# A change to a kernel

A Trainium2 kernel in raw Bass. Each change is traced through the code before it is run; then its result is given, and at the end why.

## The inputs

The reference program's inputs, by name, type and shape:

~~~text
x: float32 [128, 32, 512]
cond_128: float32 [128, 128]
fside_S_0: float32 [32]
L0_cond_W0: float32 [128, 128]
L0_cond_b0: float32 [128]
L0_cond_W1: float32 [128, 128]
L0_cond_b1: float32 [128]
L0_cond_W2: float32 [128, 8]
L0_cond_b2: float32 [8]
L0_cond_weight: float32 [8, 32, 32, 1]
L0_cond_bias_k: float32 [8, 32]
L0_attn_Wq: float32 [512, 512]
L0_attn_Wk: float32 [512, 128]
L0_attn_Wv: float32 [512, 128]
L0_attn_Wo: float32 [512, 512]
L0_cond2_weight: float32 [32, 8, 9]
L0_cond2_c_weight: float32 [32, 128]
L0_ffn_base_W: float32 [512, 512]
L0_ffn_base_b: float32 [512]
L0_ffn_router_W: float32 [15, 512]
L0_ffn_router_b: float32 [15]
L0_ffn_A: float32 [8, 16, 512]
L0_ffn_B: float32 [8, 512, 16]
L0_ffn_expert_map: int32 [15]
~~~

## The kernel

This version passes the check below. Parts that the changes do not touch are left out, as marked.

~~~python
from contextlib import ExitStack
import numpy as np
import concourse.bass as bass
from concourse import mybir
F32 = mybir.dt.float32
F32R = mybir.dt.float32r
BF16 = mybir.dt.bfloat16
I32 = mybir.dt.int32
ALU = mybir.AluOpType
ACT = mybir.ActivationFunctionType
AX = mybir.AxisListType
P = 128
B = 128
S = 32
D = 512
NB = P // S
G = B // NB
HD = 16
HALF = HD // 2
NKV = 8
NQ = 4
HK = NKV // 2
KC = D // P
PH = 4
TAPS = 9
PAD = 4
SHIFTS = 3
CG = 8
NE = 8
RANK = 16
NR = 2 * NE - 1
NAR = 144
# ... lines 33 to 36 left out
C_ID = 0
# ... lines 38 to 41 left out
C_SIN = C_COS + HD
C_E = C_SIN + HD
C_N = C_E + NE
def constants():
# ... lines 46 to 50 left out
    for b in range(NB):
        c[r, C_KV + HK * b + (r // HD + 2 * (b % 2)) % HK] = 1
    c[r, C_SEQ + r // S] = 1
    inv = (np.float32(1) / np.float32(10000.0) ** (np.arange(0, HD, 2, dtype=np.float32) / np.float32(HD))).astype(np.float32)
# ... lines 55 to 57 left out
    c[:, C_E:C_N] = np.arange(NE)
# ... lines 59 to 61 left out
def peeled(t, n):
    return isinstance(t, int) and t == n
def wait(eng, sem, count):
    if not isinstance(count, int) or count > 0:
        eng.wait_ge(sem, count)
def build(nc, x, cond, fside, cW0, cb0, cW1, cb1, cW2, cb2, cweight, cbias, Wq, Wk, Wv, Wo,
          convw, convc, baseW, baseb, routerW, routerb, loraA, loraB, emap, const, out):
    with ExitStack() as ctx:
        def sb(name, shape, dt=F32):
            return ctx.enter_context(nc.sbuf_tensor(name, shape, dt))
        def sem(name):
            return ctx.enter_context(nc.semaphore(name))
        cst = sb("cst", [P, C_N])
        ident = cst[:, C_ID:C_ID + P]
# ... lines 76 to 81 left out
        wo_hi = sb("wo_hi", [P, NQ, D], F32R)
        wo_lo = sb("wo_lo", [P, NQ, D], F32R)
        ffn_hi = sb("ffn_hi", [P, PH, D + NAR], F32R)
        ffn_lo = sb("ffn_lo", [P, PH, D + NAR], F32R)
        base_hi, ar_hi = ffn_hi[:, :, 0:D], ffn_hi[:, :, D:D + NAR]
        base_lo, ar_lo = ffn_lo[:, :, 0:D], ffn_lo[:, :, D:D + NAR]
# ... lines 88 to 90 left out
        mixb = sb("mixb", [P, B * S])
        scratch = sb("scratch", [P, B * S])
        convW = sb("convW", [SHIFTS * S, S // CG, PH, CG])
        biasT = sb("biasT", [P, B])
        basebB = sb("basebB", [P, D])
        routerbB = sb("routerbB", [P, NR])
        emapB = sb("emapB", [P, NR], I32)
        emapF = sb("emapF", [P, NR])
        expert = sb("expert", [P, NE, NR])
        raw = sb("raw", [P, 4096 + 3 * D])
# ... lines 101 to 108 stand in the diff
        raw2 = sb("raw2", [P, 4 * D])
        rawo = raw2[:, :].rearrange("p (g n) -> p g n", g=NQ)
        x1c = raw2[:, D:2 * D].rearrange("p (j n) -> p j n", j=PH)
        x1b = raw2[:, 2 * D:3 * D].rearrange("p (j n) -> p j n", j=PH)
        outS = raw2[:, 3 * D:4 * D]
        raw3 = sb("raw3", [P, 4 * D])
        rawbase = raw3[:, :].rearrange("p (j n) -> p j n", j=PH)
# ... lines 116 to 150 left out
        cvR = sb("cvR", [S, PH, SHIFTS, CG, PH])
        warm = sb("warm", [P, 1])
        zero = sb("zero", [P, 1])
# ... lines 154 to 160 left out
        qT = qk_t[:, 0:D].rearrange("p (b g q) -> p b g q", b=NB, g=NQ)
        kT = qk_t[:, D:2 * D].rearrange("p (b k m) -> p b k m", b=NB, k=HK)
        vS = sb("vS", [P, P])
        vB = sb("vB", [P, NB, 2, 2 * HD])
        mx = sb("mx", [P, NB * NKV])
        sm = sb("sm", [P, NB * NKV])
        rz = sb("rz", [P, NB * NKV])
        oT_hi = sb("oT_hi", [P, NQ, NB, S], F32R)
        oT_lo = sb("oT_lo", [P, NQ, NB, S], F32R)
        x1p = sb("x1p", [P, PH, P + 2])
        x1 = x1p[:, :, 1:P + 1]
# ... lines 172 to 174 left out
        arS = sb("arS", [P, NAR])
        lg = sb("lg", [P, NR])
        ex = sb("ex", [P, NR])
# ... lines 178 to 181 left out
        rest = sb("rest", [P, NR])
        sel = sb("sel", [P, NR])
        selE = sb("selE", [P, NE, NR])
        we = sb("we", [P, NE])
        hw = sb("hw", [P, NE, RANK])
        hwT_hi = sb("hwT_hi", [P, P], F32R)
        hwT_lo = sb("hwT_lo", [P, P], F32R)
        mixb_dram = nc.dram_tensor("mixb_dram", [B, S], F32, kind="Internal").ap()
        v_dram = nc.dram_tensor("v_dram", [P, P], F32, kind="Internal").ap()
        x1_dram = nc.dram_tensor("x1_dram", [NB * PH, CG * PH, P + 2], F32, kind="Internal").ap()
        mixw_dram = nc.dram_tensor("mixw_dram", [B, S, S], F32, kind="Internal").ap()
        bank = [ctx.enter_context(nc.psum_tensor(f"bank{i}", [P, 512], F32)) for i in range(0)]
        ps = ctx.enter_context(nc.psum_tensor("ps", [P, 8, 512], F32))
        names = ("const cond cc fside cW0 cW1 cW2 cb0 cb1 cb2 cbias cw cwL wq0 wq1 wq2 wq3 wkv wo base A B R convw basebB "
                 "routerbB emap").split()
        ld = {n: sem("ld_" + n) for n in names}
        cT_ps, cT_sb, cc_ps, cc_sb = sem("cT_ps"), sem("cT_sb"), sem("cc_ps"), sem("cc_sb")
        mixb_in2, wq_lo_pool, pads_sb, q_ps = sem("mixb_in2"), sem("wq_lo_pool"), sem("pads_sb"), sem("q_ps")
        h1_ps, h1_sb, h2_ps, h2_sb = sem("h1_ps"), sem("h1_sb"), sem("h2_ps"), sem("h2_sb")
        lg_ps, aM, aE, aZ, att_sb = sem("lg_ps"), sem("aM"), sem("aE"), sem("aZ"), sem("att_sb")
        attT_ps, attT_sb = sem("attT_ps"), sem("attT_sb")
        aggb_ps, aggb_sb = sem("aggb_ps"), sem("aggb_sb")
        aggb_dram, mixb_in = sem("aggb_dram"), sem("mixb_in")
        cwI_sb, cvR_sb, cv_ps = sem("cwI_sb"), sem("cvR_sb"), sem("cv_ps")
        warm_sb, aggw_ps, aggw_act, aggw_dve = sem("warm_sb"), sem("aggw_ps"), sem("aggw_act"), sem("aggw_dve")
        mixw_zero, mixw_out1, mixw_out, mixw0_sb = sem("mixw_zero"), sem("mixw_out1"), sem("mixw_out"), sem("mixw0_sb")
        mixw_in2, mixw_in = sem("mixw_in2"), sem("mixw_in")
        cwB_sb, cwR_ps, attE0, weighed_sb, mix0_sb = sem("cwB_sb"), sem("cwR_ps"), sem("attE0"), sem("weighed_sb"), sem("mix0_sb")
        biasR_sb, ones_sb, mixb0_ps, mixb0_sb = sem("biasR_sb"), sem("ones_sb"), sem("mixb0_ps"), sem("mixb0_sb")
        baseT_ps, arT_ps, loraT_ps = sem("baseT_ps"), sem("arT_ps"), sem("loraT_ps")
# ... lines 212 to 218 stand in the diff
        qkv_ps, rope_t, qk_sb = sem("qkv_ps"), sem("rope_t"), sem("qk_sb")
        vS_sb, v_out, vB_in = sem("vS_sb"), sem("v_out"), sem("vB_in")
        qT_ps, kT_ps, qT_sb, kT_sb = sem("qT_ps"), sem("kT_ps"), sem("qT_sb"), sem("kT_sb")
        s_ps, mx_sb, sx_sb, p_sb = sem("s_ps"), sem("mx_sb"), sem("sx_sb"), sem("p_sb")
        sm_sb, rz_sb, pn0_sb, pn_sb = sem("sm_sb"), sem("rz_sb"), sem("pn0_sb"), sem("pn_sb")
        pT_ps, pT_sb, o_ps = sem("pT_ps"), sem("pT_sb"), sem("o_ps")
        oT_hi_sb, oT_hi_dve, oT_lo_sb = sem("oT_hi_sb"), sem("oT_hi_dve"), sem("oT_lo_sb")
        wo_ps, x1_sb, x1b_sb, x1c_sb = sem("wo_ps"), sem("x1_sb"), sem("x1b_sb"), sem("x1c_sb")
        z_ps, zs_sb, z_hi_sb, z_lo_sb = sem("z_ps"), sem("zs_sb"), sem("z_hi_sb"), sem("z_lo_sb")
        convW_sb, fsideR_sb = sem("convW_sb"), sem("fsideR_sb")
        ar_ps, ar_sb, lg_sb, top_sb = sem("ar_ps"), sem("ar_sb"), sem("lg_sb"), sem("top_sb")
        ex_sb, top2_sb, rest_sb, sel_sb, selE_sb = sem("ex_sb"), sem("top2_sb"), sem("rest_sb"), sem("sel_sb"), sem("selE_sb")
        we_sb, hw_sb, hwT_ps, hwT_hi_sb, hwT_lo_sb = sem("we_sb"), sem("hw_sb"), sem("hwT_ps"), sem("hwT_hi_sb"), sem("hwT_lo_sb")
        ffn_ps, last_ps, last_sb, out_sb = sem("ffn_ps"), sem("last_ps"), sem("last_sb"), sem("out_sb")
# ... lines 233 to 236 left out
        def load_mixw(eng, lo, hi, done):
            for b in range(NB):
                eng.dma_start(mixw[S * b:S * (b + 1), lo:hi, b, :],
                              mixw_dram.rearrange("(g b) i o -> b i g o", b=NB)[b, :, lo:hi, :]).then_inc(done, 16)
        def iterate(eng, steps):
            for t in range(-1, 4):
                steps(t)
            with eng.Fori(4, G - 1) as t:
                steps(t)
# ... lines 246 to 252 stand in the diff
            return w[:, :, :, :].rearrange("p g (b a) q -> p a g b q", a=2)[:, a, :, :, :]
        def value_bank(a, t):
            if peeled(t, G - 1):
                return (4, 0)[a]
            return (4, 7)[a]
        def heads_ps(a, t):
            return ps[:, value_bank(a, t), 0:2 * P].rearrange("p (b g q) -> p g b q", b=NB // 2, g=NQ)
        block = ctx.enter_context(nc.Block())
        @block.sync
        def _(sp):
# ... lines 263 to 268 left out
            sp.dma_start(ccS[:, :], convc).then_inc(ld["cc"], 16)
            sp.dma_start(fsideS[:, :], fside.rearrange("(a o) -> a o", a=1)).then_inc(ld["fside"], 16)
            sp.wait_ge(ld["cW1"], 16)
            sp.wait_ge(ld["cb1"], 16)
            sp.dma_start(xm[:, :], group(x_g, 0)).then_inc(xm_in, 16)
            for c in range(KC):
# ... lines 275 to 296 stand in the diff
            def load_values(u):
                sp.wait_ge(v_out, 16 * (u + 1))
                for k in range(HK):
                    at = HD * (k % 2)
                    sp.dma_start(vB[S * k:S * (k + 1), :, :, at:at + HD].rearrange("m b h d -> m (b h) d"),
                                 v_dram.rearrange("(m b) (h k d) -> k m (b h) d", b=NB, h=2, d=HD)[k]).then_inc(vB_in, 16)
            sp.wait_ge(pads_sb, 1)
            store_values(0)
            load_values(0)
# ... lines 306 to 317 stand in the diff
            def load_bias(u):
                sp.dma_start(mixb[:, bass.ds(u * P, P)],
                             mixb_dram.rearrange("(g b) s -> g (b s)", b=NB)[bass.ds(u, 1), :].rearrange("a n -> (a n)")
                             .partition_broadcast(P)).then_inc(mixb_in2, 16)
            def steps(t):
                if live(t + 2) and not peeled(t, 0):
                    sp.wait_ge(y_ps, t + 2)
                    sp.dma_start(xm[:, :], group(x_g, t + 2)).then_inc(xm_in, 16)
                if peeled(t, G - 1):
                    load_values(t)
                if live(t - 1):
                    sp.wait_ge(x1_out, 16 * t)
                    for s in range(SHIFTS):
                        sp.dma_start(xc[S * s:S * (s + 1), :, :],
# ... lines 332 to 337 stand in the diff
                    store_output(t)
                if live(t + 1):
                    store_values(t + 1)
                if live(t):
                    sp.wait_ge(x1_sb, t + 1)
                    sp.dma_start(x1_dram.rearrange("q (i j) n -> (q i) j n", j=PH), x1p[:, :, :]).then_inc(x1_out, 16)
# ... lines 344 to 355 left out
        def _(pe):
# ... lines 357 to 367 left out
            nc.tensor.transpose(ps[:, 0, 0:P], condS[:, :], ident).then_inc(cT_ps, 1)
# ... lines 369 to 375 left out
            for h in range(2):
                last = mm(ps[:, 6, h * P:(h + 1) * P], cwB[:, h, :, :].rearrange("p b i -> p (b i)"), ident,
# ... lines 378 to 386 left out
            nc.tensor.transpose(ps[0:2 * S, 0, 0:P], attP[:, :, :].rearrange("p h k -> p (h k)"), ident).then_inc(attT_ps, 1)
# ... lines 388 to 397 left out
                    rows = slice(S * h, S * h + NCOND)
                    mm(ps[:, 6 + h, :], attT[rows, :], cwI[rows, :, :].rearrange("k i o -> k (i o)"),
                       start=True, stop=True).then_inc(aggw_ps, 1)
            def keep_warm(products):
                for _ in range(products):
                    mm(ps[:, 0, :], wo_hi[:, 0, 0:P], wo_hi[:, 1, :], start=True, stop=True)
# ... lines 404 to 411 stand in the diff
                                                   ident)
                    last.then_inc(baseT_ps, 1)
            def prepare_ar():
                pe.wait_ge(ld["A"], 16)
                pe.wait_ge(ld["R"], 16)
                pe.wait_ge(aggw_act, 1)
                pe.wait_ge(aggw_dve, 1)
                for j in range(PH):
                    at = ps[:, 6 + j // 2, :].rearrange("p (c n) -> p c n", c=2)[:, j % 2, :]
                    nc.tensor.transpose(at[:, 0:P], rawA.rearrange("o (p j) -> o j p", j=PH)[:, j, :], ident)
                    last = nc.tensor.transpose(at[:, P:P + NR],
                                               rawR[0:NR, :].rearrange("o (p j) -> o j p", j=PH)[:, j, :],
                                               cst[0:NR, C_ID:C_ID + NR])
                    if j % 2:
                        last.then_inc(arT_ps, 1)
            def prepare_conv():
                pe.wait_ge(cvR_sb, 1)
                for j in range(PH):
                    nc.tensor.transpose(ps[0:SHIFTS * S, 3, j * S:(j + 1) * S],
                                        cvR[:, j, :, :, :].rearrange("o s i a -> o (s i a)"),
                                        cst[0:S, C_ID:C_ID + S])
                pe.wait_ge(fsideR_sb, 1)
                pe.wait_ge(ones_sb, 1)
                mm(ps[:, 3, P:P + B], ccT[:, :, :, :].rearrange("p g j o -> p (g j o)"), condT[:, :], start=True, stop=False)
# ... lines 436 to 445 stand in the diff
                wait(pe, out_sb, u - 3)
                for c in range(KC):
                    last = mm(ps[:, 2, c * P:(c + 1) * P], xm[:, c * P:(c + 1) * P],
                              mixw[:, bass.ds(u, 1), :, :].rearrange("p a b o -> p (a b o)"),
                              start=True, stop=True)
                last.then_inc(y_ps, 1)
# ... lines 452 to 492 left out
            def project(u):
                pe.wait_ge(oT_hi_sb, u + 1)
                pe.wait_ge(oT_hi_dve, u + 1)
                wait(pe, x1_sb, u)
                for n, (a, b) in enumerate(((oT_hi, wo_hi), (oT_hi, wo_lo), (oT_lo, wo_hi))):
                    if n == 2:
                        pe.wait_ge(oT_lo_sb, u + 1)
                    for g in range(NQ):
                        last = mm(ps[:, 3, :], a[:, g, :, :].rearrange("p b q -> p (b q)"), b[:, g, :],
                                  start=(n == 0 and g == 0), stop=(n == 2 and g == NQ - 1))
                last.then_inc(wo_ps, 1)
            def transpose_qk(t):
# ... lines 505 to 507 left out
                nc.tensor.transpose(ps[:, 5, 0:P], qk[:, D:D + P], ident).then_inc(kT_ps, 1)
                for g in range(NQ):
                    last = nc.tensor.transpose(ps[:, 4, g * P:(g + 1) * P], qk[:, g * P:(g + 1) * P], ident)
                last.then_inc(qT_ps, 1)
            def feed_forward(u):
# ... lines 513 to 516 left out
                for n, (a, b) in enumerate(terms):
                    last = mm(ps[:, 7, 0:D - BASE6 + NAR], a, b[:, BASE6:D + NAR], start=(n == 0), stop=(n == len(terms) - 1))
# ... lines 519 to 524 left out
            def last_feed_forward():
# ... lines 526 to 528 left out
                for n, (a, b) in enumerate(high):
                    mm(ps[:, 7, 0:NAR], a, b[:, D:D + NAR], start=(n == 0), stop=False)
                pe.wait_ge(z_lo_sb, G)
                for n, (a, b) in enumerate(low):
                    last = mm(ps[:, 7, 0:NAR], a, b[:, D:D + NAR], start=False, stop=(n == PH - 1))
# ... lines 534 to 559 left out
            def transpose_z(u):
                pe.wait_ge(zs_sb, u + 1)
                for b in range(NB):
                    last = nc.tensor.transpose(ps[:, 3 if peeled(u, G - 1) else 7, b * P:(b + 1) * P], zs[:, b * P:(b + 1) * P], ident)
                last.then_inc(zT_ps, 1)
            def transpose_p(t):
# ... lines 566 to 569 left out
                for b in range(NB):
                    for h in range(2):
                        at = 2 * (b % 2) + h
                        last = nc.tensor.transpose(ps[:, 2 + 2 * (b // 2), at * P:(at + 1) * P],
                                                   pr[:, (NB * h + b) * P:(NB * h + b + 1) * P], ident)
                    if b % 2:
                        last.then_inc(pT_ps, 1)
            def values(t):
# ... lines 578 to 585 stand in the diff
                for b in range(NB):
                    for h in range(2):
                        for r in range(2):
                            rows = slice(2 * S * r, 2 * S * (r + 1))
                            to = S * (2 * h + (r + b) % 2)
                            last = mm(ps[to:to + S, value_bank(b % 2, t), b // 2 * P:(b // 2 + 1) * P],
                                      vB[rows, b, h, :], prT[rows, 2 * b + h, :], start=True, stop=True)
                last.then_inc(o_ps, 1)
            def transpose_hw(u):
# ... lines 595 to 606 stand in the diff
                    transpose_z(t - 2)
                if peeled(t, G + 1):
                    lora(t - 3)
                if peeled(t, -1):
                    pe.wait_ge(mixw0_sb, 1)
                if peeled(t, 3):
                    pe.wait_ge(mixw_in, 16 * NB)
                if peeled(t, 0):
                    pe.wait_ge(mixw_in2, 16 * NB)
                if live(t + 1):
                    mix(t + 1)
                if peeled(t, -1):
                    first_bias()
                    mixing_weights()
                if peeled(t, 2):
# ... lines 622 to 629 stand in the diff
                    last_feed_forward()
                if live(t + 1):
                    queries(t + 1)
                    keys_values(t + 1)
                if peeled(t, -1):
                    prepare_conv()
                if peeled(t, 0):
                    pe.wait_ge(convW_sb, 1)
                if peeled(t, G - 1):
                    pe.wait_ge(sx_sb, 2 * G)
# ... lines 640 to 648 stand in the diff
                    keep_warm(4)
                    conv(t - 1)
                if live(t - 2):
                    transpose_hw(t - 2)
                if peeled(t, G + 1):
                    keep_warm(2)
                    last_lora()
                if live(t - 1) and not peeled(t, G):
                    conv(t - 1)
                if live(t) and not peeled(t, G - 1):
                    values(t)
                if live(t - 2) and not (isinstance(t, int) and t >= G - 1):
                    lora(t - 2)
                if peeled(t, 0):
                    pe.wait_ge(wo_hi_sb, NQ)
                    pe.wait_ge(wo_lo_sb, NQ)
                if live(t):
                    project(t)
                if peeled(t, G - 1):
                    lora(t - 2)
            iterate(pe, steps)
        @block.scalar
        def _(act):
# ... lines 672 to 694 left out
            for c in range(KC):
                act.wait_ge(ld[f"wq{c}"], 16)
                copy(wqkv_hi[:, c, 0:D].rearrange("p (g k d) -> p g k d", g=NQ, k=NKV),
                     rawq[:, c, :].rearrange("p (k g d) -> p g k d", k=NKV, g=NQ)).then_inc(wqkv_hi_sb, 1)
            def prepare_kv():
                act.wait_ge(ld["wkv"], 32)
                copy(wqkv_hi[:, :, D:D + 2 * P], rawkv).then_inc(wqkv_hi_sb, 1)
# ... lines 702 to 707 stand in the diff
                act.wait_ge(mixw_zero, 1)
                act.wait_ge(mixw_out1, 16)
                load_mixw(act, 1, 4, mixw_in2)
            def prepare_wo(heads):
                act.wait_ge(ld["wo"], 16 * NKV)
                for g in heads:
                    copy(wo_hi[:, g, :].rearrange("p (j n) -> p j n", j=PH),
                         rawo[:, g, :].rearrange("p (n j) -> p j n", j=PH)).then_inc(wo_hi_sb, 1)
            def prepare_base(phases):
                for j in phases:
                    act.wait_ge(baseT_ps, j + 1)
                    copy(base_hi[:, j, :], ps[:, base_bank(j), :]).then_inc(base_hi_sb, 1)
# ... lines 720 to 722 left out
            def prepare_ar():
                for h in range(2):
                    act.wait_ge(arT_ps, h + 1)
                    act.wait_ge(pads_sb, 1)
                    copy(ar_hi[:, 2 * h:2 * h + 2, 0:P + NR],
                         ps[:, 6 + h, :].rearrange("p (c n) -> p c n", c=2)[:, :, 0:P + NR]).then_inc(ar_hi_sb, 1)
            def exponentials(t, h):
                act.wait_ge(sx_sb, 2 * t + 1 + h)
                nc.scalar.activation(pr[:, D * h:D * (h + 1)], sx[:, D * h:D * (h + 1)], ACT.Exp, scale=HD ** -0.5).then_inc(p_sb, 1)
            def keep_values():
                for b in range(NB):
                    rows = slice(S * b, S * (b + 1))
                    if b % 2 == 0:
                        copy(vS[rows, :], ps[rows, 1, P:2 * P])
                        continue
                    pairs, pairs_ps = (w.rearrange("p (h r d) -> p r h d", h=2, r=2) for w in (vS[rows, :], ps[rows, 1, P:2 * P]))
                    for r in range(2):
                        last = copy(pairs[:, r, :, :], pairs_ps[:, 1 - r, :, :])
                last.then_inc(vS_sb, 1)
            def transposed_p(t, h):
                act.wait_ge(pT_ps, 2 * t + 1 + h)
                copy(prT[:, 4 * h:4 * h + 4, :].rearrange("p k n -> p (k n)"), ps[:, 2 + 2 * h, :]).then_inc(pT_sb, 1)
            def high_hwT(t):
                act.wait_ge(hwT_ps, t - 1)
                copy(hwT_hi[:, :], ps[:, 7, 0:P]).then_inc(hwT_hi_sb, 1)
            def next_y_hi(u):
# ... lines 749 to 771 stand in the diff
                    exponentials(t, 0)
                if live(t - 2):
                    act.wait_ge(ar_ps, t - 1)
                    at = 0 if peeled(t, G + 1) else D - BASE6
                    copy(arS[:, :], ps[:, 7, at:at + NAR]).then_inc(ar_sb, 1)
                if live(t):
                    exponentials(t, 1)
                if live(t - 2):
# ... lines 780 to 788 stand in the diff
                    transposed_p(t, 1)
                if live(t - 2) and not peeled(t, G - 1):
                    high_hwT(t)
                if live(t) and not peeled(t, G - 1):
                    transposed_p(t, 1)
                if live(t):
                    act.wait_ge(o_ps, t + 1)
# ... lines 796 to 803 stand in the diff
            iterate(act, steps)
# ... lines 805 to 812 stand in the diff
                                      ).then_inc(cwI_sb, 1)
            pool.wait_ge(cwI_sb, 2)
            nc.gpsimd.memset(ones8, 1.0).then_inc(ones_sb, 1)
# ... lines 816 to 827 stand in the diff
                nc.gpsimd.tensor_tensor(wqkv_lo[:, c, 0:D].rearrange("p (g k d) -> p g k d", g=NQ, k=NKV),
                                        rawq[:, c, :].rearrange("p (k g d) -> p g k d", k=NKV, g=NQ),
                                        wqkv_hi[:, c, 0:D].rearrange("p (g k d) -> p g k d", g=NQ, k=NKV).bitcast(F32),
                                        ALU.subtract).then_inc(wq_lo_pool, 1)
            pool.wait_ge(ld["wkv"], 32)
            pool.wait_ge(wqkv_hi_sb, KC + 1)
            nc.gpsimd.tensor_tensor(wqkv_lo[:, :, D:D + 2 * P], rawkv, wqkv_hi[:, :, D:D + 2 * P].bitcast(F32),
                                    ALU.subtract).then_inc(wq_lo_pool, 1)
            def prepare_wo(heads):
                for g in heads:
                    pool.wait_ge(wo_hi_sb, g + 1)
                    nc.gpsimd.tensor_tensor(wo_lo[:, g, :].rearrange("p (j n) -> p j n", j=PH),
                                            rawo[:, g, :].rearrange("p (n j) -> p j n", j=PH),
                                            wo_hi[:, g, :].rearrange("p (j n) -> p j n", j=PH).bitcast(F32),
                                            ALU.subtract).then_inc(wo_lo_sb, 1)
            def first_half(t):
                p3 = pr[:, 0:D].rearrange("p (h m) -> p h m", m=S)
                pool.wait_ge(rz_sb, 2 * t + 1)
                nc.gpsimd.tensor_tensor(p3, p3, rz[:, 0:16].unsqueeze(2).broadcast_to([P, 16, S]), ALU.mult).then_inc(pn0_sb, 1)
            def steps(t):
                if live(t + 1) and not peeled(t, -1):
# ... lines 849 to 855 stand in the diff
                if peeled(t, 0):
                    prepare_wo((2, 3))
                if live(t + 1) and not peeled(t, -1):
                    pool.wait_ge(rope_t, 2 * (t + 2))
                    nc.gpsimd.tensor_tensor(qk[:, :], t1, t2[:, :], ALU.add).then_inc(qk_sb, 1)
                if live(t - 1):
                    wait(pool, out_sb, t - 1)
                    pool.wait_ge(x1c_sb, t)
                    if peeled(t, 1):
                        pool.wait_ge(pads_sb, 1)
                    nc.gpsimd.tensor_tensor(x1b, x1c, zero[:, :].unsqueeze(2).broadcast_to([P, PH, P]), ALU.add).then_inc(x1b_sb, 1)
                if live(t):
                    pool.wait_ge(x1_sb, t + 1)
# ... lines 869 to 874 left out
        def _(dve):
# ... lines 876 to 882 left out
            for h in range(2):
                v.memset(query16[h * P // 2 + S:(h + 1) * P // 2, :], 0.0)
                rows = slice(h * P // 2, h * P // 2 + S)
                v.tensor_copy(query16[rows, :].rearrange("p (g q) -> p g q", q=S),
                              cst[rows, C_ID + h * P // 2:C_ID + h * P // 2 + S].unsqueeze(1).broadcast_to([S, NQ, S]))
# ... lines 888 to 927 left out
            def prepare_q(c):
                dve.wait_ge(ld[f"wq{c}"], 16)
                dve.wait_ge(wqkv_hi_sb, c + 1)
                minus(wqkv_lo[:, c, 0:D].rearrange("p (g k d) -> p g k d", g=NQ, k=NKV),
                      rawq[:, c, :].rearrange("p (k g d) -> p g k d", k=NKV, g=NQ),
                      wqkv_hi[:, c, 0:D].rearrange("p (g k d) -> p g k d", g=NQ, k=NKV)).then_inc(wqkv_lo_sb, 1)
            def first_y_lo():
                dve.wait_ge(y_hi_sb, 1)
                minus(y_lo[:, :], ys[:, :], y_hi[:, :]).then_inc(y_lo_sb, 1)
            def keep_mixing_weights():
                dve.wait_ge(aggw_ps, 2)
                v.tensor_copy(aggS[:, S // 2:S, :].rearrange("p i o -> p (i o)"), ps[:, 7, :]).then_inc(aggw_dve, 1)
            def order_taps():
                dve.wait_ge(ld["convw"], 16)
                dve.wait_ge(cvZ_sb, 1)
                taps = cvS[:, :].rearrange("o (i k) -> o i k", i=CG)
                for j in range(PH):
                    for s in range(SHIFTS):
                        at = PH * s - j
                        lo, hi = max(0, -at), min(PH, TAPS - at)
                        last = v.tensor_copy(cvR[:, j, s, :, lo:hi], taps[:, :, at + lo:at + hi])
# ... lines 949 to 952 left out
            def prepare_conv():
                dve.wait_ge(cv_ps, 1)
                v.tensor_copy(biasT[:, :], ps[:, 3, P:P + B])
                v.tensor_copy(convW[:, :, :, :], ps[0:SHIFTS * S, 3, 0:PH * S].rearrange("p (j g o) -> p g j o", j=PH, o=CG)
                              ).then_inc(convW_sb, 1)
            def prepare_base(phases):
# ... lines 959 to 964 stand in the diff
                dve.wait_ge(emapF_sb, 1)
                v.tensor_tensor(selE[:, :, :], emapF[:, :].unsqueeze(1).broadcast_to([P, NE, NR]),
                                cst[:, C_E:C_E + NE].unsqueeze(2).broadcast_to([P, NE, NR]), ALU.is_equal).then_inc(emapF_sb, 1)
                dve.wait_ge(emapF_sb, 2)
                v.tensor_scalar(expert[:, :, :], selE[:, :, :], LORA_SCALE, None, ALU.mult).then_inc(emapF_sb, 1)
            def prepare_lora():
                dve.wait_ge(lora_hi_sb, 1)
                minus(lora_lo[:, :], ps[:, 6, :], lora_hi[:, :]).then_inc(lora_lo_sb, 1)
            def prepare_ar():
                for h in range(2):
                    dve.wait_ge(ar_hi_sb, h + 1)
                    last = minus(ar_lo[:, 2 * h:2 * h + 2, 0:P + NR],
                                 ps[:, 6 + h, :].rearrange("p (c n) -> p c n", c=2)[:, :, 0:P + NR],
                                 ar_hi[:, 2 * h:2 * h + 2, 0:P + NR])
                last.then_inc(prep_sb, 1)
                dve.wait_ge(ld["routerbB"], 16)
            def route(u):
                dve.wait_ge(ar_sb, u + 1)
                v.tensor_tensor(lg[:, :], arS[:, P:P + NR], routerbB[:, :], ALU.add).then_inc(lg_sb, 1)
                dve.wait_ge(lg_sb, u + 1)
                v.tensor_reduce(top[:, :], lg[:, :], AX.X, ALU.max, negate=True).then_inc(top_sb, 1)
            def route2(u):
# ... lines 987 to 998 left out
                v.tensor_tensor(selE[:, :, :], sel[:, :].unsqueeze(1).broadcast_to([P, NE, NR]), expert[:, :, :],
# ... lines 1000 to 1003 left out
                v.scalar_tensor_tensor(hw[:, :, :], arS[:, 0:P].rearrange("p (e r) -> p e r", e=NE), exR[:, :],
                                       we[:, :].unsqueeze(2).broadcast_to([P, NE, RANK]), ALU.mult, ALU.mult
                                       ).then_inc(hw_sb, 1)
            def rope(t, n, ready, at, width):
                dve.wait_ge(ready, t + 1)
                wait(dve, qk_sb, t)
                h = width // HD
                src, a, b = (w.rearrange("p (h d) -> p h d", d=HD) for w in
                             (ps[:, n, 0:width], t1[:, at:at + width], t2[:, at:at + width]))
                v.tensor_tensor(a, src, cst[:, C_COS:C_SIN].unsqueeze(1).broadcast_to([P, h, HD]), ALU.mult)
# ... lines 1014 to 1017 left out
                last.then_inc(rope_t, 1)
# ... lines 1019 to 1073 left out
            def steps(t):
                if live(t):
                    keys(t)
                if live(t - 1):
# ... lines 1078 to 1081 left out
                    v.tensor_tensor(x1, ps[:, 3, :].rearrange("p (j n) -> p j n", j=PH),
                                    xr[:, :].rearrange("p (n j) -> p j n", j=PH), ALU.add).then_inc(x1_sb, 1)
                if live(t - 2):
                    dve.wait_ge(z_hi_sb, t - 1)
                    minus(z_lo[:, :, :].rearrange("p j (q o) -> p j q o", o=CG), z_transposed(t - 2),
                          z_hi[:, :, :].rearrange("p j (q o) -> p j q o", o=CG)).then_inc(z_lo_sb, 1)
                if peeled(t, G) or peeled(t, G + 1):
# ... lines 1089 to 1106 stand in the diff
                if peeled(t, 2):
                    prepare_lora()
# ... lines 1109 to 1119 stand in the diff
                    rope(t + 1, 1, qkv_ps, D, P)
                    dve.wait_ge(rope_t, 2)
                    v.tensor_tensor(qk[:, :], t1, t2[:, :], ALU.add).then_inc(qk_sb, 1)
                    prepare_conv()
                if live(t - 2) and not (peeled(t, G - 1) or peeled(t, G)):
                    low_hwT(t)
                if live(t + 1) and not peeled(t, -1):
# ... lines 1127 to 1138 stand in the diff
_INS = ["x", "cond_128", "fside_S_0", "L0_cond_W0", "L0_cond_b0", "L0_cond_W1", "L0_cond_b1", "L0_cond_W2",
        "L0_cond_b2", "L0_cond_weight", "L0_cond_bias_k", "L0_attn_Wq", "L0_attn_Wk", "L0_attn_Wv", "L0_attn_Wo",
        "L0_cond2_weight", "L0_cond2_c_weight", "L0_ffn_base_W", "L0_ffn_base_b", "L0_ffn_router_W",
        "L0_ffn_router_b", "L0_ffn_A", "L0_ffn_B", "L0_ffn_expert_map"]
def kernel(**inputs):
    import concourse.bacc as bacc
    from concourse.bass_utils import run_bass_kernel_spmd
# ... lines 1146 to 1152 left out
    out = nc.dram_tensor("out", (B, S, D), F32, kind="ExternalOutput").ap()
# ... lines 1154 to 1156 left out
~~~

## The check

Each version is built for the chip and then run in the instruction-level simulator with its race detector on. The run must end, and the outputs must be finite and agree with the reference within bounds. A version can fail by a data race, a semaphore race, a deadlock, NaN or inf, wrong values, a read of memory that it has not written, or a refusal by the build. The simulator fills memory that was never written with NaN and refuses most reads of bytes that still belong to an earlier tile.

## Change 1, to the kernel above

~~~diff
--- before.py
+++ after.py
@@ -101,8 +101,9 @@
         rawq = raw[:, 0:2048].rearrange("p (c n) -> p c n", c=KC)
         rawkv = raw[:, 2048:3072].rearrange("p (c n) -> p c n", c=KC)
         rawA = raw[:, 3072:3584]
-        rawB = raw[:, 3584:4096].rearrange("p (j e r) -> p j e r", e=NE, j=PH)
+        rawB = raw[:, 3584:4096].rearrange("p (e j r) -> p e j r", e=NE, j=PH)
         rawR = raw[:, 4096:4608]
+        phB = raw[:, 4608:5120].rearrange("p (j e r) -> p j e r", e=NE, j=PH)
         sx = raw[:, 0:1024]
         pr = raw[:, 1024:2048]
         prT = raw[:, 2048:3072].rearrange("p (k n) -> p k n", k=NKV)
@@ -212,7 +213,7 @@
         base_hi_sb, base_lo_sb = sem("base_hi_sb"), sem("base_lo_sb")
         ar_hi_sb, ar_lo_sb, lora_hi_sb, lora_lo_sb = sem("ar_hi_sb"), sem("ar_lo_sb"), sem("lora_hi_sb"), sem("lora_lo_sb")
         wqkv_hi_sb, wqkv_lo_sb, wo_hi_sb, wo_lo_sb = sem("wqkv_hi_sb"), sem("wqkv_lo_sb"), sem("wo_hi_sb"), sem("wo_lo_sb")
-        emapF_sb, prep_sb = sem("emapF_sb"), sem("prep_sb")
+        emapF_sb, prep_sb, phB_sb = sem("emapF_sb"), sem("prep_sb"), sem("phB_sb")
         xm_in, xr_in, out_st = sem("xm_in"), sem("xr_in"), sem("out_st")
         x1_out, xc_in, zT_ps, x1pad_sb, cvZ_sb = sem("x1_out"), sem("xc_in"), sem("zT_ps"), sem("x1pad_sb"), sem("cvZ_sb")
         y_ps, ys_sb, y_hi_sb, y_lo_sb = sem("y_ps"), sem("ys_sb"), sem("y_hi_sb"), sem("y_lo_sb")
@@ -246,7 +247,7 @@
             for t in range(G - 1, G + 2):
                 steps(t)
         def base_bank(j):
-            return (6, 5, 6, 7)[j]
+            return (6, 7, 3, 2)[j]
         def z_transposed(u):
             return ps[:, 3 if peeled(u, G - 1) else 7, :].rearrange("p (q j o) -> p j q o", j=PH, o=CG)
         def heads(w, a):
@@ -275,22 +276,18 @@
                 sp.dma_start(rawq[:, c, :], Wq[c * P:(c + 1) * P, :]).then_inc(ld[f"wq{c}"], 16)
             sp.dma_start(rawkv[:, :, 0:P], Wk.rearrange("(c p) n -> p c n", p=P)).then_inc(ld["wkv"], 16)
             sp.dma_start(rawkv[:, :, P:2 * P], Wv.rearrange("(c p) n -> p c n", p=P)).then_inc(ld["wkv"], 16)
+            for k in range(NKV):
+                sp.dma_start(rawo[HD * k:HD * (k + 1), :, :],
+                             Wo.rearrange("(k g d) n -> k d g n", k=NKV, g=NQ)[k]).then_inc(ld["wo"], 16)
             sp.dma_start(rawA, loraA.rearrange("e r l -> (e r) l")).then_inc(ld["A"], 16)
             sp.dma_start(rawR[0:NR, :], routerW).then_inc(ld["R"], 16)
-            for j in range(PH):
-                sp.dma_start(rawB[:, j, :, :], loraB.rearrange("e (p j) r -> j p e r", j=PH)[j]).then_inc(ld["B"], 16)
             sp.wait_ge(y_ps, 1)
             sp.dma_start(xm[:, :], group(x_g, 1)).then_inc(xm_in, 16)
             sp.wait_ge(aggb_sb, 1)
             sp.dma_start(mixb_dram, aggb[:, :]).then_inc(aggb_dram, 16)
-            for k in range(NKV):
-                sp.dma_start(rawo[HD * k:HD * (k + 1), :, :],
-                             Wo.rearrange("(k g d) n -> k d g n", k=NKV, g=NQ)[k]).then_inc(ld["wo"], 16)
             mixb_row = mixb_dram.rearrange("b s -> (b s)")
             sp.wait_ge(aggb_dram, 16)
             sp.dma_start(mixb[:, P:4 * P], mixb_row[P:4 * P].partition_broadcast(P)).then_inc(mixb_in, 16)
-            sp.wait_ge(mixw_in2, 16 * NB)
-            sp.dma_start(rawbase, baseW.rearrange("(p j) l -> p j l", j=PH)).then_inc(ld["base"], 16)
             def store_values(u):
                 sp.wait_ge(vS_sb, u + 1)
                 sp.dma_start(v_dram.rearrange("(m b) c -> b m c", b=NB), vS[:, :]).then_inc(v_out, 16)
@@ -306,12 +303,11 @@
             sp.dma_start(xr[:, :], group(x_g, 0)).then_inc(xr_in, 16)
             sp.wait_ge(y_ps, 2)
             sp.dma_start(xm[:, :], group(x_g, 2)).then_inc(xm_in, 16)
+            sp.dma_start(rawbase, baseW.rearrange("(p j) l -> p j l", j=PH)).then_inc(ld["base"], 16)
             sp.wait_ge(mixw_zero, 1)
             sp.wait_ge(aggw_act, 1)
             sp.wait_ge(aggw_dve, 1)
             sp.dma_start(mixw_dram[4 * NB:B, :, :], aggS[4 * NB:B, :, :]).then_inc(mixw_out, 16)
-            sp.wait_ge(mixw_out, 16)
-            load_mixw(sp, 4, G, mixw_in)
             def store_output(t):
                 sp.wait_ge(out_sb, t - 1)
                 sp.dma_start(group(out_g, t - 2), outS).then_inc(out_st, 16)
@@ -332,6 +328,11 @@
                                      x1_dram[:, :, s:s + P].rearrange("q r n -> r q n")).then_inc(xc_in, 16)
                 if live(t) and not peeled(t, 0) and not peeled(t, G - 1):
                     load_values(t)
+                if peeled(t, 1):
+                    sp.dma_start(rawB.rearrange("p e j r -> p e (j r)"), loraB.rearrange("e (p j) r -> p e (j r)", j=PH)
+                                 ).then_inc(ld["B"], 16)
+                    sp.wait_ge(mixw_out, 16)
+                    load_mixw(sp, 4, G, mixw_in)
                 if peeled(t, G):
                     store_output(t - 1)
                 if live(t - 2) and not peeled(t, G - 1):
@@ -404,8 +405,8 @@
             def prepare_base(phases):
                 pe.wait_ge(ld["base"], 16)
                 for j in phases:
-                    if j >= 2:
-                        pe.wait_ge(base_lo_sb, j - 1)
+                    if j == 2:
+                        pe.wait_ge(x1_sb, 1)
                     for jo in range(PH):
                         last = nc.tensor.transpose(ps[:, base_bank(j), jo * P:(jo + 1) * P],
                                                    rawbase[:, jo, :].rearrange("o (p j) -> o j p", j=PH)[:, j, :],
@@ -436,10 +437,10 @@
                 mm(ps[:, 3, P:P + B], fsideR[:, :, :, :].rearrange("p g j o -> p (g j o)"), ones8[0:1, :], start=False, stop=True
                    ).then_inc(cv_ps, 1)
             def prepare_lora():
-                pe.wait_ge(ld["B"], 16 * PH)
+                pe.wait_ge(phB_sb, 1)
                 for j in range(PH):
                     last = nc.tensor.transpose(ps[:, 6, j * P:(j + 1) * P],
-                                               rawB[:, j, :, :].rearrange("p e r -> p (e r)"), ident)
+                                               phB[:, j, :, :].rearrange("p e r -> p (e r)"), ident)
                 last.then_inc(loraT_ps, 1)
             def mix(u):
                 pe.wait_ge(xm_in, 16 * (u + 1))
@@ -578,8 +579,10 @@
                 pe.wait_ge(vB_in, 16 * HK * (t + 1))
                 if live(t - 2) and not peeled(t, G - 1):
                     pe.wait_ge(hwT_lo_sb, t - 1)
+                if peeled(t, 0):
+                    pe.wait_ge(prep_sb, 1)
                 if peeled(t, 1):
-                    pe.wait_ge(base_lo_sb, PH)
+                    pe.wait_ge(base_lo_sb, 3)
                 pe.wait_ge(pT_sb, 2 * t + 2)
                 if not isinstance(t, int):
                     mm(ps[0:S, 4, 0:2], convW[:, 0, :, :].rearrange("p j o -> p (j o)"), xc[:, 0, 0:2], start=True, stop=True)
@@ -595,12 +598,8 @@
                 pe.wait_ge(hw_sb, u + 1)
                 nc.tensor.transpose(ps[:, 7, 0:P], hw[:, :, :].rearrange("p e r -> p (e r)"), ident).then_inc(hwT_ps, 1)
             def steps(t):
-                if peeled(t, 1):
-                    pe.wait_ge(base_lo_sb, 2)
                 if live(t):
                     transpose_qk(t)
-                if peeled(t, 0):
-                    prepare_ar()
                 if peeled(t, 2):
                     pe.wait_ge(base_lo_sb, PH)
                 if live(t - 2):
@@ -622,8 +621,10 @@
                     prepare_lora()
                 if live(t):
                     scores(t)
+                if peeled(t, 0):
+                    prepare_ar()
                 if peeled(t, 1):
-                    prepare_base((2, 3))
+                    prepare_base((0, 1, 2))
                 if live(t - 2) and not peeled(t, G + 1):
                     feed_forward(t - 2)
                 if peeled(t, G + 1):
@@ -640,9 +641,6 @@
                     keep_warm(6)
                 if live(t):
                     transpose_p(t)
-                if peeled(t, 0):
-                    pe.wait_ge(prep_sb, 1)
-                    prepare_base((0, 1))
                 if peeled(t, G - 1):
                     values(t)
                 if peeled(t, G):
@@ -702,6 +700,7 @@
             def keep_mixing_weights():
                 act.wait_ge(aggw_ps, 1)
                 copy(aggS[:, 0:S // 2, :].rearrange("p i o -> p (i o)"), ps[:, 6, :]).then_inc(aggw_act, 1)
+            def pass_mixing_weights():
                 act.wait_ge(aggw_act, 1)
                 act.wait_ge(aggw_dve, 1)
                 act.dma_start(mixw_dram[NB:4 * NB, :, :], aggS[NB:4 * NB, :, :]).then_inc(mixw_out1, 16)
@@ -749,23 +748,24 @@
                 act.wait_ge(ys_sb, u + 1)
                 copy(y_hi[:, :], ys[:, :]).then_inc(y_hi_sb, 1)
             def steps(t):
+                if peeled(t, 0):
+                    act.wait_ge(rope_t, 2)
+                    keep_values()
                 if live(t):
                     act.wait_ge(qT_ps, t + 1)
                     copy(qT, ps[:, 4, :].rearrange("p (g b q) -> p b g q", g=NQ, b=NB)).then_inc(qT_sb, 1)
                 if live(t - 2):
                     act.wait_ge(zT_ps, t - 1)
                     copy(z_hi[:, :, :].rearrange("p j (q o) -> p j q o", o=CG), z_transposed(t - 2)).then_inc(z_hi_sb, 1)
-                if peeled(t, 0):
-                    act.wait_ge(rope_t, 2)
-                    keep_values()
-                    prepare_ar()
                 if live(t + 1):
                     next_y_hi(t + 1)
                 if peeled(t, 0):
+                    prepare_wo((2, 3))
+                if peeled(t, -1):
+                    keep_mixing_weights()
+                    prepare_kv()
+                    pass_mixing_weights()
                     prepare_wo((0, 1))
-                if peeled(t, -1):
-                    prepare_kv()
-                    keep_mixing_weights()
                 if peeled(t, 2):
                     prepare_lora()
                 if live(t):
@@ -780,9 +780,9 @@
                     act.wait_ge(top_sb, t - 1)
                     nc.scalar.activation(ex[:, :], lg[:, :], ACT.Exp, bias=top[:, :], accum_out=exZ[:, :]).then_inc(ex_sb, 1)
                 if peeled(t, 0):
-                    prepare_wo((2, 3))
+                    prepare_ar()
                 if peeled(t, 1):
-                    prepare_base((2, 3))
+                    prepare_base((0, 1, 2))
                 if live(t):
                     transposed_p(t, 0)
                 if live(t) and peeled(t, G - 1):
@@ -796,8 +796,8 @@
                     copy(heads(oT_hi, 0), heads_ps(0, t)).then_inc(oT_hi_sb, 1)
                 if peeled(t, G - 1):
                     high_hwT(t)
-                if peeled(t, 0):
-                    prepare_base((0, 1))
+                if peeled(t, 1):
+                    prepare_base((3,))
                 if live(t + 1) and not peeled(t, -1):
                     act.wait_ge(rope_t, 2 * (t + 2))
                     keep_values()
@@ -805,8 +805,15 @@
         @block.gpsimd
         def _(pool):
             nc.gpsimd.memset(mixw[:, :, :, :], 0.0).then_inc(mixw_zero, 1)
+            nc.gpsimd.memset(zero[:, :], 0.0)
+            nc.gpsimd.memset(vB[:, :, :, :], 0.0)
+            nc.gpsimd.memset(x1p[:, :, :], 0.0)
+            nc.gpsimd.memset(cvR[:, :, :, :, :], 0.0).then_inc(cvZ_sb, 1)
+            nc.gpsimd.memset(ar_hi[:, :, P + NR:NAR].bitcast(F32), 0.0)
+            nc.gpsimd.memset(ar_lo[:, :, P + NR:NAR].bitcast(F32), 0.0).then_inc(pads_sb, 1)
             pool.wait_ge(ld["cw"], 32)
             pool.wait_ge(mixw_zero, 1)
+            pool.wait_ge(pads_sb, 1)
             for h in range(2):
                 rows = slice(S * h, S * h + NCOND)
                 nc.gpsimd.tensor_copy(cwI[rows, :, :], cwS[rows, :, S // 2 * h:S // 2 * (h + 1)].rearrange("k o i -> k i o")
@@ -816,12 +823,6 @@
             pool.dma_start(emapB[:, :], emap.partition_broadcast(P)).then_inc(ld["emap"], 16)
             pool.dma_start(routerbB[:, :], routerb.partition_broadcast(P)).then_inc(ld["routerbB"], 16)
             pool.dma_start(basebB[:, :], baseb.partition_broadcast(P)).then_inc(ld["basebB"], 16)
-            nc.gpsimd.memset(zero[:, :], 0.0)
-            nc.gpsimd.memset(vB[:, :, :, :], 0.0)
-            nc.gpsimd.memset(x1p[:, :, :], 0.0)
-            nc.gpsimd.memset(cvR[:, :, :, :, :], 0.0).then_inc(cvZ_sb, 1)
-            nc.gpsimd.memset(ar_hi[:, :, P + NR:NAR].bitcast(F32), 0.0)
-            nc.gpsimd.memset(ar_lo[:, :, P + NR:NAR].bitcast(F32), 0.0).then_inc(pads_sb, 1)
             for c in (1, 3):
                 pool.wait_ge(ld[f"wq{c}"], 16)
                 pool.wait_ge(wqkv_hi_sb, c + 1)
@@ -849,7 +850,7 @@
                     pool.wait_ge(y_hi_sb, t + 2)
                     nc.gpsimd.tensor_tensor(y_lo[:, :], ys[:, :], y_hi[:, :].bitcast(F32),
                                             ALU.subtract).then_inc(y_lo_sb, 1)
-                if peeled(t, 0):
+                if peeled(t, -1):
                     prepare_wo((0, 1))
                 if live(t):
                     first_half(t)
@@ -959,6 +960,9 @@
                 for j in phases:
                     dve.wait_ge(base_hi_sb, j + 1)
                     minus(base_lo[:, j, :], ps[:, base_bank(j), :], base_hi[:, j, :]).then_inc(base_lo_sb, 1)
+            def order_lora():
+                dve.wait_ge(ld["B"], 16)
+                v.tensor_copy(phB, rawB.rearrange("p e j r -> p j e r")).then_inc(phB_sb, 1)
             def prepare_experts():
                 dve.wait_ge(ld["emap"], 16)
                 v.tensor_copy(emapF[:, :], emapB[:, :]).then_inc(emapF_sb, 1)
@@ -1089,18 +1093,16 @@
                     output(t - 1)
                 if peeled(t, -1):
                     prepare_q(0)
-                    prepare_q(2)
                     first_mixing_bias()
                     dve.wait_ge(mixb0_sb, 1)
                 if peeled(t, 0):
                     dve.wait_ge(mixb_in, 16)
                 if live(t + 1):
                     next_y(t + 1)
-                if peeled(t, 0):
-                    prepare_ar()
                 if peeled(t, -1):
+                    prepare_q(2)
+                    first_y_lo()
                     keep_bias()
-                    first_y_lo()
                     keep_mixing_weights()
                     order_taps()
                     prepare_experts()
@@ -1109,11 +1111,13 @@
                 if live(t):
                     softmax(t)
                     normalize(t)
+                if peeled(t, 0):
+                    prepare_ar()
                 if live(t - 2):
                     route(t - 2)
                     route2(t - 2)
                 if peeled(t, 1):
-                    prepare_base((2, 3))
+                    prepare_base((0, 1, 2))
                 if live(t + 1):
                     rope(t + 1, 0, q_ps, 0, D)
                 if peeled(t, -1):
@@ -1127,12 +1131,13 @@
                     rope(t + 1, 1, qkv_ps, D, P)
                 if live(t):
                     low_oT(t)
-                if peeled(t, 0):
-                    prepare_base((0, 1))
                 if live(t - 1):
                     conv_bias(t)
                 if peeled(t, G - 1) or peeled(t, G):
                     low_hwT(t)
+                if peeled(t, 1):
+                    prepare_base((3,))
+                    order_lora()
                 if live(t - 2) and not (peeled(t, G - 1) or peeled(t, G)):
                     output(t)
             iterate(dve, steps)
~~~

### Trace

1. Hunks in the diff's order.
- `rawB` is re-laid as (e j r); new `phB` covers raw columns 4608:5120.
- New semaphore `phB_sb`.
- `base_bank` goes from (6,5,6,7) to (6,7,3,2).
- SP prologue: the Wo loads go earlier; the four B loads and the `mixw_in2` wait before the rawbase load are removed.
- SP prologue: the rawbase load goes after the `xm` load of group 2; `load_mixw(sp, 4, G, mixw_in)` leaves.
- SP t=1: one B load, the `mixw_out` wait, `load_mixw`.
- PE `prepare_base`: the `base_lo_sb` wait is replaced by `x1_sb` 1 at j=2.
- PE `prepare_lora`: waits `phB_sb`, reads `phB`.
- PE `values`: `prep_sb` at t=0, `base_lo_sb` 3 at t=1.
- PE `steps` head: the `base_lo_sb` 2 wait and `prepare_ar` leave.
- PE `steps` middle: `prepare_ar` after scores(0); `prepare_base((0, 1, 2))` at t=1.
- PE `steps` tail: `prepare_base((0, 1))` leaves.
- ACT: `keep_mixing_weights` is split, `keep_values` goes first at t=0, the wo, ar and base calls move; base phase 3 comes late at t=1.
- Pool: memsets move before cwI; `prepare_wo((0, 1))` moves to t=-1.
- DVE: new `order_lora`; q(2), `first_y_lo`, ar and base calls move; base phase 3 comes late at t=1.

2. Sizes. `raw` has 4096 + 3*512 = 5632 columns, so `phB`, ending at 5120, fits. It holds 4*8*16 = 512 columns, as does `rawB`. Other names over columns 4608:5120 would be in lines left out, so their lifetimes cannot be settled here.

3. B chain. SP issues one DMA, so `ld["B"]` reaches 16. DVE waits `ld["B"], 16`, copies p e j r to p j e r into `phB`, and increments `phB_sb`. PE at t=2 waits `phB_sb, 1`. For fixed j, the transpose reads 8*16 = 128 columns in (e r) order, as before. The old count 16*PH has no waiter left. The DRAM view `e (p j) r -> p e (j r)` gives the element order of `rawB`. The layout is sound.

4. Does rawbase lose protection with the `mixw_in2` wait? The load now follows `sp.wait_ge(y_ps, 2)`. That increment comes from mix(1) at t=0, and PE executes `pe.wait_ge(mixw_in2, 16 * NB)` before mix(1). The old wait is therefore implied by the new place.

5. Can SP starve others by loading mixw late? PE needs `mixw_in` only at t=3, before mix(4). SP reaches its t=1 block after `x1_out` 16 and `load_values(1)`, both served by earlier work. `mixw_out` was issued in the prologue. No cycle shows there.

6. Pool reordering. `pads_sb` now rises before cwI, and Pool waits `pads_sb, 1` afterwards. SP's `sp.wait_ge(pads_sb, 1)` and ACT's copy of `ar_hi` wait on the same single increment. Pool's `prepare_wo((0, 1))` at t=-1 needs `wo_hi_sb` 1 and 2, and ACT makes those at t=-1 once `ld["wo"]` reaches 16*NKV = 128. SP issues the eight Wo loads before its `y_ps` wait, so ACT is not held by mix(0). Whether the other names on `raw2` are in use at that time is partly in lines left out.

7. The ar chain at t=0. PE runs scores(0), then `prepare_ar` into banks 6 and 7; `arT_ps` reaches 2. ACT, after `exponentials(0, 1)`, copies to `ar_hi`. DVE, after softmax and normalize, subtracts and raises `prep_sb`. PE waits `prep_sb, 1` in values(0), after transpose_p(0). DVE's softmax needs scores, which PE has already issued, so no circular wait appears. The banks of `scores` are in lines left out.

8. The base chain: count `baseT_ps` by hand. Each phase in PE's `prepare_base` ends with `last.then_inc(baseT_ps, 1)`.
- t=-1: no call.
- t=0: the old call `prepare_base((0, 1))` is deleted and nothing replaces it.
- t=1: `prepare_base((0, 1, 2))` brings `baseT_ps` to 3.

9. Consumers at t=1. ACT's `prepare_base((0, 1, 2))` waits for 1, 2, 3 and raises `base_hi_sb` to 3. DVE follows, raising `base_lo_sb` to 3. PE's j=2 wait on `x1_sb` 1 is fed at DVE's t=1 head, which needs only project(0). values(1) waits `base_lo_sb, 3`, which is met, so `o_ps` can reach 2 and ACT can do its `oT_hi` copy. ACT then runs `prepare_base((3,))`, whose line is `act.wait_ge(baseT_ps, j + 1)`, so 4.

10. Is there a fourth increment on PE? After values(1), PE's `steps` goes to `project(1)`, then t=2. Following the printed body of PE's `steps` from its `def` to `iterate(pe, steps)`, the hunks and listing join without a gap: the hunk at 595 to 606, listing 607 to 621, the hunk at 622 to 629, listing 630 to 639, the hunk at 640 to 648, then listing. No `prepare_base((3,))` stands among them. `values` and `project` are also fully printed and have none.

11. Could a left-out helper such as `conv` or `lora` issue phase 3? Those lines are unchanged by the diff. The previous version already issued all four phases through (0, 1) and (2, 3), and its waits run exactly to 4. A hidden fourth transpose would have been a fifth phase call there. The hunk offsets also leave no room for an unprinted PE insertion: offset +1 entering line 640, minus three lines, gives -2, and the next hunk is -702/+700. The fourth increment does not exist.

12. Consequence. ACT stalls for ever at `baseT_ps` 4 in t=1. DVE stalls in its `prepare_base((3,))` at `base_hi_sb` 4, so `order_lora` never runs. PE at t=2 reaches `pe.wait_ge(base_lo_sb, PH)` with the value 3 and stops. That wait stands before anything PE could send that would release ACT.

13. Bank 2 for phase 3 and bank 3 for phase 2: bank 3 is ordered behind x1 by `x1_sb` 1 and before project(1) by `base_lo_sb` 3. Bank 2 is never written for phase 3. The bank used by `conv(0)` is in lines left out.

14. Weighing. The missing PE phase 3 is certain on every schedule and stops three engines around t=1 and t=2. A race through an unseen alias (Wo into `raw2`, or the ar transposes beside scores) would come earlier but is only possible. The forecast is a hang on `baseT_ps` reaching only 3 of 4.

Verdict before the run: it deadlocks (chance of passing: 2 in 100).

### Result

The version deadlocked.

~~~text
DeadlockException: Deadlock detected!
simulate(): machine quiescent with 20 timeline(s) still parked — deadlock:
  core 0 I-124: parked on SemWait { wait: SyncWait { sync_type: semaphore, id: 203, ant_name: Some("vS_sb"), wait_mode: sem_ge_imm, wait_value: Some(3), wait_reg: None }, receive_overhead_ns: 0 }
  core 0 I-1401: parked on SemWait { wait: SyncWait { sync_type: semaphore, id: 172, ant_name: Some("baseT_ps"), wait_mode: sem_ge_imm, wait_value: Some(4), wait_reg: None }, receive_overhead_ns: 8 }
  core 0 I-1611: parked on SemWait { wait: SyncWait { sync_type: semaphore, id: 225, ant_name: Some("x1_sb"), wait_mode: sem_ge_imm, wait_value: Some(2), wait_reg: None }, receive_overhead_ns: 8 }
[cut]
~~~

## Trying a fix

Steps 8 to 12 found it. `baseT_ps` parked at 4 is ACT's `prepare_base((3,))`, `vS_sb` 3 is SP's `store_values(2)`, `x1_sb` 2 is Pool's wait; the rest is cut. PE must issue phase 3 after values(1), whose `pT_sb` 4 wait frees bank 2.

~~~diff
--- before.py
+++ after.py
@@ -656,4 +656,6 @@
                 if live(t) and not peeled(t, G - 1):
                     values(t)
+                if peeled(t, 1):
+                    prepare_base((3,))
                 if live(t - 2) and not (isinstance(t, int) and t >= G - 1):
                     lora(t - 2)
~~~

The fourth `baseT_ps` increment now comes at t=1, before project(1), and needs nothing that ACT or DVE do after phase 3. Bank 2 is read out under `pT_sb` 4, and PE's wait for `base_lo_sb` PH at the head of t=2 guards mix(3). The risks are a left-out use of bank 2 by `conv`, and an alias of `phB` in `raw` that the hang hid, since `order_lora` never ran. Chance of passing: 77 in 100.

The patched version passed the check.

The run confirms the missing phase 3: one call on PE lets the program end (the patched version was not run on a chip). It cures the fault and gives up no part of the change. A place after `project(1)` would likely also do. The doubts about `conv`'s bank and a `phB` alias were guesses at left-out lines; the pass shows neither as a fault. No run tested the other hunks alone.

## Why change 1 failed

The rule comes from the code: a wait for a count that no instruction produces never passes. Before the change, PE, ACT and DVE each called phases (0, 1) at t=0 and (2, 3) at t=1, so increments and waits both ended at 4. A chip would hang too (not run); the Trainium skill's "Debugging Trainium Hangs" lists unsatisfiable semaphore waits as a usual cause.

The trace in hindsight. The forecast was right, by the real cause. Steps 8 to 10 decided it. Step 11's offsets, +1 and -2, also recount correctly.

Step 6 is false in "so ACT is not held by mix(0)": at t=-1 ACT runs `next_y_hi(0)`, with `act.wait_ge(ys_sb, 1)`, before `prepare_wo((0, 1))`. The filling of `ys` is left out but likely follows mix(0). Only the Wo loads are free of it, and no cycle results.

Step 9 says too much in "which needs only project(0)": DVE's t=1 body runs `keys(1)` before the x1 addition, and four lines before that addition are left out. PE calls `transpose_qk(1)`, which raises `kT_ps`, before `prepare_base`, so the forecast is not changed.

Step 12's stop of PE at `base_lo_sb` rests partly on left-out waits in `transpose_qk`. The doubts over aliases of `phB` and `raw2`, the banks of `scores` and the bank of `conv(0)` were guesses; the patched version keeps those lines and passed the simulator's check.

To carry over. When a change regroups a helper's phases and each engine has its own copy of it, list the phases that every engine calls and compare the producer's total increments with the highest count awaited.
